# A change to a kernel

A Trainium2 kernel in raw Bass. Each change is traced through the code before it is run; then its result is given, and at the end why.

## The inputs

From the reference program:

~~~python
kernel_name = 'mk_seq_postln_d1_jaxref_r4_eec7fc'
_drawn_inputs = setup_inputs
def setup_inputs(seed: int=0):
    np.random.seed(seed)
    _w = jnp.asarray
    def _L0_attn_setup():
        import jax, jax.numpy as jnp
        import numpy as np
        B, T, C = (2, 512, 256)
        N_HEAD = 16
        HEAD_DIM = C // N_HEAD
        ATTN_MODE = 'local'
        LOCAL_ATTN_CTX = 64
        def build_mask(n, attn_mode, local_attn_ctx):
            i = jnp.arange(n)[:, None]
            j = jnp.arange(n)[None, :]
            causal = j <= i
            if attn_mode == 'all':
                return causal
            if attn_mode == 'local':
                return causal & (j >= i - local_attn_ctx)
            if attn_mode == 'strided':
                return causal & (j % local_attn_ctx == 0)
            raise ValueError(attn_mode)
        key = jax.random.key(seed)
        k1, k2, k3 = jax.random.split(key, 3)
        s = 0.02
        return {'x': jax.random.normal(k1, (B, T, C), dtype=jnp.float32), 'W_attn': jax.random.normal(k2, (C, 3 * C), dtype=jnp.float32) * s, 'b_attn': jnp.zeros((3 * C,), dtype=jnp.float32), 'W_proj': jax.random.normal(k3, (C, C), dtype=jnp.float32) * s, 'b_proj': jnp.zeros((C,), dtype=jnp.float32)}
    _L0_attn_in = _L0_attn_setup()
    def _L0_ffn_setup():
        import jax, jax.numpy as jnp
        import numpy as np
        LN_EPS = 1e-12
        key = jax.random.key(seed)
        ks = jax.random.split(key, 8)
        B, S, H, I, E = (4, 512, 256, 1024, 8)
        sH = 1.0 / np.sqrt(H)
        sI = 1.0 / np.sqrt(I)
        return {'hidden_states': jax.random.normal(ks[0], (B, S, H), dtype=jnp.float32), 'Wr': jax.random.uniform(ks[1], (E, H), jnp.float32, -sH, sH), 'W1': jax.random.uniform(ks[2], (E, H, I), jnp.float32, -sH, sH), 'b1': jax.random.uniform(ks[3], (E, I), jnp.float32, -sH, sH), 'Wo': jax.random.uniform(ks[4], (I, H), jnp.float32, -sI, sI), 'bo': jax.random.uniform(ks[5], (H,), jnp.float32, -sI, sI), 'gamma': jnp.ones((H,), jnp.float32), 'beta': jnp.zeros((H,), jnp.float32)}
    _L0_ffn_in = _L0_ffn_setup()
    _d = {'L0_attn_x': _L0_attn_in['x'], 'L0_attn_W_attn': _L0_attn_in['W_attn'], 'L0_attn_b_attn': _L0_attn_in['b_attn'], 'L0_attn_W_proj': _L0_attn_in['W_proj'], 'L0_attn_b_proj': _L0_attn_in['b_proj'], 'L0_ffn_Wr': _L0_ffn_in['Wr'], 'L0_ffn_W1': _L0_ffn_in['W1'], 'L0_ffn_b1': _L0_ffn_in['b1'], 'L0_ffn_Wo': _L0_ffn_in['Wo'], 'L0_ffn_bo': _L0_ffn_in['bo'], 'L0_ffn_gamma': _L0_ffn_in['gamma'], 'L0_ffn_beta': _L0_ffn_in['beta']}
    _x0 = _d['L0_attn_x']
    _d['L0_attn_x'] = jax.random.normal(jax.random.fold_in(jax.random.key(seed), 1), (2, 2048, 256), dtype=_x0.dtype)
    del _x0
    return _d
def setup_inputs(seed=0):
    import zlib
    import numpy as np
    out = dict(_drawn_inputs(seed))
    spreads = {'L0_attn_b_attn': (0.0, 0.1),
     'L0_attn_b_proj': (0.0, 0.1),
     'L0_ffn_gamma': (1.0, 0.2),
     'L0_ffn_beta': (0.0, 0.1)}
    factors = {'L0_attn_W_attn': 3.177, 'L0_ffn_b1': 8.0, 'L0_ffn_bo': 5.907}
    for name, (base, spread) in spreads.items():
        noise = np.random.default_rng([zlib.crc32(name.encode()), seed]).standard_normal(out[name].shape)
        drawn = base * np.exp(spread * noise) if base else spread * noise
        out[name] = jnp.asarray(drawn.astype(out[name].dtype))
    for name, factor in factors.items():
        out[name] = (out[name] * factor).astype(out[name].dtype)
    return out
~~~

## The kernel

This version passes the check below. Parts that the changes do not touch are left out, as marked.

~~~python
import concourse.bass as bass
from concourse import mybir
from contextlib import ExitStack
def attention_then_routed_ffn(
    nc: bass.Bass,
    x: bass.AP,
    w_attn: bass.AP,
    b_attn: bass.AP,
    w_proj: bass.AP,
    b_proj: bass.AP,
    w_router: bass.AP,
    w1: bass.AP,
    b1: bass.AP,
    w_out: bass.AP,
    b_out: bass.AP,
    gamma: bass.AP,
    beta: bass.AP,
    out: bass.AP,
):
    f32, f16, bf16 = mybir.dt.float32, mybir.dt.float16, mybir.dt.bfloat16
    i32, u32 = mybir.dt.int32, mybir.dt.uint32
    ALU = mybir.AluOpType
    ACT = mybir.ActivationFunctionType
    AX = mybir.AxisListType
    P = 128
    B, T, C = x.shape
    E, _, I = w1.shape
    N = B * T
    HEADS = 16
    HD = C // HEADS
    BLK = 64
    SCALE = float(HD) ** -0.5
    TILES = N // P
    SEQ = T // P
    CC = C // P
    CH = HEADS // CC
    PAIRS = CH // 2
    UNITS_T = CC * 2
    IC = I // P
    SLOT_TILES = TILES + E - 1
    REGION = N + P
    SLOTS = E * REGION + (E - 1) * P
    W_UP = 64.0
    W_DOWN = 1.0 / W_UP
    EPS_OUTER, EPS_FFN = 1e-5, 1e-12
    MASKED = -1e30
    ROW = C + 1
    NO_TOKEN = 1 << 20
    UNITS = E * CC
# ... lines 50 to 53 left out
    slots = nc.dram_tensor("slots", [SLOTS, ROW], f32, kind="Internal").ap()
    def wait(eng, sem, count):
        if not isinstance(count, int) or count > 0:
            eng.wait_ge(sem, count)
    ctx = ExitStack()
    with ctx:
        def sb(name, shape, dt):
            return ctx.enter_context(nc.sbuf_tensor(name, shape, dt))
        def sem(name):
            return ctx.enter_context(nc.semaphore(name))
# ... lines 64 to 74 left out
        bv = sb("bv", [P, C], f32)
        bp = sb("bp", [P, C], f32)
        bo = sb("bo", [P, C], f32)
        gam = sb("gam", [P, C], f32)
        bet = sb("bet", [P, C], f32)
        wr_in = sb("wr_in", [E, C], f32)
        wrT = sb("wrT", [P, CC, E], f32)
        b1_in = sb("b1_in", [E * IC, P], f32)
        b1T = sb("b1T", [P, E * IC], f32)
        ident = sb("ident", [P, P], f32)
        ident_b = sb("ident_b", [P, P], bf16)
        mask_q = sb("mask_q", [P, 2, P], bf16)
        minus1 = sb("minus1", [P, P], bf16)
        band = sb("band", [P, CH], f32)
        before = sb("before", [P, P], bf16)
        ones_b = sb("ones_b", [P, P], bf16)
        fill = sb("fill", [P, ROW], f32)
        power, zero, eps_outer, eps_ffn = (sb(n, [P, 1], f32) for n in ("power", "zero", "eps_outer", "eps_ffn"))
        xin = [sb(f"xin{k}", [P, C], f32) for k in range(2)]
        xres = [sb(f"xres{k}", [P, C], f32) for k in range(2)]
        xT = [sb(f"xT_{s}", [P, CC, P], f16) for s in ("hi", "lo")]
        q = sb("q", [P, 2, CC, 2, BLK], f16)
        qbd = [sb(f"qbd{k}", [P, 2, CC, 2, CH, BLK], f16) for k in range(2)]
        k_ = [sb(f"k{k}", [P, 2, CC, BLK + P], f16) for k in range(2)]
        v_cur = [sb(f"v_cur{k}", [P, HEADS, HD + 1], f32) for k in range(2)]
        v_mid = [sb(f"v_mid{k}", [P, HEADS, HD + 1], f32) for k in range(2)]
        mx = [sb(f"mx{k}", [P, PAIRS], f32) for k in range(2)]
        diag = [sb(f"diag{k}", [P, PAIRS, P], bf16) for k in range(2)]
        probs = [sb(f"probs{u}", [P, PAIRS, P], f32) for u in range(UNITS_T)]
        rden = sb("rden", [P, CC, 2 * PAIRS], f32)
        att = sb("att", [P, 2, CC, PAIRS, HD], f32)
        attT = [sb(f"attT_{s}", [P, 2, 2, BLK], f16) for s in ("hi", "lo")]
        y = sb("y", [P, C], f32)
        stats = sb("stats", [P, 6], f32)
        meanvar = sb("meanvar", [P, 2], f32)
        veps = sb("veps", [P, 1], f32)
        rstd = sb("rstd", [P, 1], f32)
        x1T = sb("x1T", [P, CC, P], f32)
        row = [sb(f"row{k}", [P, ROW], f32) for k in range(2)]
        two_tiles = sb("two_tiles", [P, 1], f32)
# ... lines 115 to 161 left out
        ps = ctx.enter_context(nc.psum_tensor("ps", [P, 8, 512], f32))
        ps_x = ps[:, 0, 0:CC * P].rearrange("p (k t) -> p k t", k=CC)
        ps_qk = ps[:, 0, :].rearrange("p (m t) -> p m t", m=2 * CC)
        ps_m = ps[:, 1, :]
        ps_rank = ps_m[:, C:C + 2 * E]
        ps_aT = ps_m[:, 0:C].rearrange("p (b e q) -> p e b q", b=2, e=2)
        ps_s = [ps[:, 2 + k, :] for k in range(2)]
        ps_t = [ps[:, 4 + k, :] for k in range(2)]
        ps_o = ps[:, 6:6 + CC, 0:2 * PAIRS * 2 * (HD + 1)].rearrange("p c (n o) -> p c n o", o=2 * (HD + 1))
        ps_h = [ps[:, 2 * k:2 * k + 2, :] for k in range(2)]
        ps_y = [ps[:, 4 + k, 0:C] for k in range(2)]
        ps_sx = [ps[:, 6 + k, 0:CC * P].rearrange("p (k t) -> p k t", k=CC) for k in range(2)]
        qkv_w_ld, attn_w_ld, ffn_w_ld = sem("qkv_w_ld"), sem("attn_w_ld"), sem("ffn_w_ld")
        xin_ld = [sem(f"xin_ld{k}") for k in range(2)]
        xres_ld = [sem(f"xres_ld{k}") for k in range(2)]
        w1_ld, fill_st, pad_st = sem("w1_ld"), sem("fill_st"), sem("pad_st")
        disp_st = [sem(f"disp_st{k}") for k in range(2)]
        consts_done, consts_step = sem("consts_done"), sem("consts_step")
        qbd_done = sem("qbd_done")
        whi_done, wlo_done = sem("whi_done"), sem("wlo_done")
        setupT_done, setupT_out = sem("setupT_done"), sem("setupT_out")
        xT_done, xh_done, xl_done = sem("xT_done"), sem("xh_done"), sem("xl_done")
        qk_done, qkh_done, qkl_done = sem("qk_done"), sem("qkh_done"), sem("qkl_done")
        kcar_done = sem("kcar_done")
        v_done, v_out, vlow_done, vhigh_done = sem("v_done"), sem("v_out"), sem("vlow_done"), sem("vhigh_done")
        s_done, mx_done, diag_done, st_done = sem("s_done"), sem("mx_done"), sem("diag_done"), sem("st_done")
        exp_done, pv_done = sem("exp_done"), sem("pv_done")
        rden_done, att_done, attT_done = sem("rden_done"), sem("att_done"), sem("attT_done")
        ah_done, al_done = sem("ah_done"), sem("al_done")
        proj_done, xrb_done, y_done = sem("proj_done"), sem("xrb_done"), sem("y_done")
        bn_done, mv_done, rstd_done = sem("bn_done"), sem("mv_done"), sem("rstd_done")
        x1_done, number_done, x1T_done, x1T_out = sem("x1_done"), sem("number_done"), sem("x1T_done"), sem("x1T_out")
        lg_done, lg_out = sem("lg_done"), sem("lg_out")
        w1h_done, w1l_done = sem("w1h_done"), sem("w1l_done")
        top_done, pick_done, first_done, onehot_done = sem("top_done"), sem("pick_done"), sem("first_done"), sem("onehot_done")
        rank_done, place_done, next_done, placed_done = sem("rank_done"), sem("place_done"), sem("next_done"), sem("placed_done")
        slotf_done, slot_done, pads_known = sem("slotf_done"), sem("slot_done"), sem("pads_known")
        table_step, bases_known, slots_known = sem("table_step"), sem("bases_known"), sem("slots_known")
# ... lines 200 to 211 left out
        QKV_LOADS, ATTN_LOADS, FFN_LOADS = 2, 4, 6
        N_CONSTS = 1
        def apart(eng):
            eng.wait_ge(attn_w_ld, 16 * ATTN_LOADS)
        def variant(t):
            if isinstance(t, int):
                return min(t % SEQ, 1)
            return (t % SEQ + (SEQ - 1)) // SEQ
        def walk_tokens(eng, body):
            body(-1, 1, -1, True, False, False, False)
            body(0, 0, 0, True, True, False, False)
            body(1, 1, 0, True, True, True, False)
            for t in range(2, 5):
                body(t, t % 2, t // 2, True, True, True, True)
            with eng.Fori(0, (TILES - 6) // 2) as i:
                body(2 * i + 5, 1, i + 2, True, True, True, True)
                body(2 * i + 6, 0, i + 3, True, True, True, True)
            body(TILES - 1, 1, (TILES - 1) // 2, False, True, True, True)
            body(TILES, 0, TILES // 2, False, False, True, True)
            body(TILES + 1, 1, TILES // 2, False, False, False, True)
        def walk_slots(eng, body):
            body(-2, 0, -1, True, False, False, False)
            body(-1, 1, -1, True, True, False, False)
            body(0, 0, 0, True, True, True, False)
            body(1, 1, 0, True, True, True, True)
            body(2, 0, 1, True, True, True, True)
            with eng.Fori(0, (SLOT_TILES - 5) // 2) as i:
                body(2 * i + 3, 1, i + 1, True, True, True, True)
                body(2 * i + 4, 0, i + 2, True, True, True, True)
            last = SLOT_TILES - 1
            body(last - 1, 1, (last - 1) // 2, False, True, True, True)
            body(last, 0, last // 2, False, False, True, True)
            body(last + 1, 1, (last + 1) // 2, False, False, False, True)
        block = ctx.enter_context(nc.Block())
        @block.sync
        def _(sp):
            sp.dma_start(xin[0][:, :], x_rows[0]).then_inc(xin_ld[0], 16)
            sp.dma_start(wa_in[:, :, :], w_attn.rearrange("(k p) n -> p k n", p=P)).then_inc(qkv_w_ld, 16)
            sp.dma_start(xin[1][:, :], x_rows[1]).then_inc(xin_ld[1], 16)
            sp.dma_start(bqk_in[:, :], b_attn[0:2 * C].unsqueeze(0)).then_inc(qkv_w_ld, 16)
            sp.dma_start(bv[:, :], b_attn[2 * C:3 * C].unsqueeze(0).broadcast_to([P, C])).then_inc(attn_w_ld, 16)
            for o in range(2):
                sp.dma_start(wp_in[:, o, :], w_proj.rearrange("(n o d) c -> o n d c", o=2, d=HD)[o])\
                    .then_inc(attn_w_ld, 16)
            sp.dma_start(bp[:, :], b_proj.unsqueeze(0).broadcast_to([P, C])).then_inc(attn_w_ld, 16)
            sp.wait_ge(consts_done, N_CONSTS)
            sp.dma_start(slots[E * REGION:SLOTS, :].rearrange("(j p) c -> p j c", p=P),
                         fill[:, :].unsqueeze(1).broadcast_to([P, E - 1, ROW])).then_inc(fill_st, 16)
            def body(t, p, hf):
                if not isinstance(t, int) or t + 2 < TILES:
                    wait(sp, xT_done, t + 1)
                    sp.dma_start(xin[p][:, :], x_rows[t + 2]).then_inc(xin_ld[p], 16)
                wait(sp, y_done, t - 1)
                sp.dma_start(xres[p][:, :], x_rows[t]).then_inc(xres_ld[p], 16)
                if p == 0:
                    wait(sp, w1l_done, 2 * hf)
                    sp.dma_start(w1_in[:, :], w1_units[hf]).then_inc(w1_ld, 16)
            for t in range(3):
                body(t, t % 2, t // 2)
            with sp.Fori(0, (TILES - 6) // 2) as i:
                body(2 * i + 3, 1, i + 1)
                body(2 * i + 4, 0, i + 2)
            for t in range(TILES - 3, TILES):
                body(t, t % 2, t // 2)
            sp.wait_ge(pads_known, 1)
            for e in range(E // 2):
                at = sp.value_load(pad_at[0:1, e:e + 1], min_val=0, max_val=SLOTS - P)
                sp.dma_start(slots[bass.ds(at, P), :], fill[:, :]).then_inc(pad_st, 16)
            sp.wait_ge(bases_known, 1)
            def rows_of(j, first, last):
                at = sp.value_load(base[0:1, bass.ds(j, 1)], min_val=0, max_val=SLOTS - P)
                return slots[bass.ds(at, P), first:last]
            sp.wait_ge(fill_st, 16)
            sp.wait_ge(pad_st, 16 * E)
            for k in range(2):
                sp.wait_ge(disp_st[k], 16 * TILES // 2)
            sp.dma_start(xa[0][:, :], rows_of(0, 0, C)).then_inc(xa_ld[0], 16)
            sp.dma_start(xa[1][:, :], rows_of(1, 0, C)).then_inc(xa_ld[1], 16)
            sp.dma_start(xr[0][:, :], rows_of(0, 0, C)).then_inc(xr_ld[0], 16)
            sp.wait_ge(sT_done, 1)
            sp.dma_start(xa[0][:, :], rows_of(2, 0, C)).then_inc(xa_ld[0], 16)
            def loads(j, p, hf):
                if not isinstance(j, int) or j + 3 < SLOT_TILES:
                    src = rows_of(j + 3, 0, C)
                    sp.wait_ge(sT_done, j + 2)
                    sp.dma_start(xa[1 - p][:, :], src).then_inc(xa_ld[1 - p], 16)
                if not isinstance(j, int) or j + 1 < SLOT_TILES:
                    src = rows_of(j + 1, 0, C)
                    wait(sp, xbe_done, j)
                    sp.dma_start(xr[1 - p][:, :], src).then_inc(xr_ld[1 - p], 16)
                src = rows_of(j, C - 1, ROW)
                wait(sp, number_out, j - 1)
                sp.dma_start(token[p][:, :], src).then_inc(token_ld[p], 16)
# ... lines 305 to 314 left out
        def _(pool):
            step = [0]
            def link(ins):
                step[0] += 1
                ins.then_inc(consts_step, 1)
                pool.wait_ge(consts_step, step[0])
            link(nc.gpsimd.memset(ident[:, :], 0.0))
            link(nc.gpsimd.affine_select(out=ident[:, :], in_=ident[:, :], compare_op=ALU.not_equal, fill=1.0,
                                         base=0, pattern=[[-1, P]], channel_multiplier=1))
            link(nc.gpsimd.tensor_copy(ident_b[:, :], ident[:, :]))
            link(nc.gpsimd.memset(fill[:, :], 0.0))
            link(nc.gpsimd.memset(fill[:, C:ROW], float(NO_TOKEN)))
            link(nc.gpsimd.memset(band[:, :], 1.0))
            link(nc.gpsimd.affine_select(out=band[:, :], in_=band[:, :], compare_op=ALU.is_ge, fill=0.0,
                                         base=0, pattern=[[-HD, CH]], channel_multiplier=1))
            link(nc.gpsimd.affine_select(out=band[:, :], in_=band[:, :], compare_op=ALU.is_ge, fill=0.0,
                                         base=HD - 1, pattern=[[HD, CH]], channel_multiplier=-1))
            nc.gpsimd.memset(bqk[:, :], 0.0)
            nc.gpsimd.memset(ones16[:, :], 1.0)
            link(nc.gpsimd.memset(mask_q[:, :, :], 0.0))
            for e in range(2):
                r = slice(BLK * e, BLK * e + BLK)
                for sign, base in ((1, 0), (-1, BLK)):
                    link(nc.gpsimd.affine_select(
                        out=mask_q[r, :, :], in_=mask_q[r, :, :], compare_op=ALU.is_ge, fill=MASKED,
                        base=base, pattern=[[0, 2], [sign, P]], channel_multiplier=-sign))
            link(nc.gpsimd.memset(mask_q[:, 0, 0:BLK], MASKED))
            nc.gpsimd.memset(minus1[:, :], -1.0)
            for k in range(2):
                nc.gpsimd.memset(v_cur[k][:, :, :], 1.0)
                nc.gpsimd.memset(v_mid[k][:, :, :], 1.0)
            nc.gpsimd.memset(k_[0][:, :, :, 0:BLK], 0.0)
            link(nc.gpsimd.memset(ones_b[:, :], 1.0))
            link(nc.gpsimd.affine_select(out=before[:, :], in_=ones_b[:, :], compare_op=ALU.is_ge, fill=0.0,
                                         base=-1, pattern=[[1, P]], channel_multiplier=-1))
            for k in range(2):
                nc.gpsimd.iota(row[k][:, C:ROW], pattern=[[0, 1]], base=k * P, channel_multiplier=1,
                               allow_small_or_imprecise_dtypes=True)
            for start in (next_slot[:, :], region_at[:, :]):
                nc.gpsimd.iota(start, pattern=[[REGION, E]], base=0, channel_multiplier=0,
# ... lines 355 to 364 left out
            pool.wait_ge(attn_w_ld, 16 * ATTN_LOADS)
            def body(t, p, hf, nxt, cur, prv, old):
                if cur:
                    pool.wait_ge(qkl_done, t + 1)
                    wait(pool, st_done, 4 * t)
                    nc.gpsimd.tensor_tensor(k_[1 - p][:, :, :, 0:BLK], k_[p][:, :, :, P:P + BLK],
                                            zero[:, :].unsqueeze(2).unsqueeze(3).broadcast_to([P, 2, CC, BLK]),
                                            ALU.add)\
                        .then_inc(kcar_done, 1)
                def diagonals(u):
                    pool.wait_ge(mx_done, 4 * t + u + 1)
                    wait(pool, st_done, 4 * t + u - 1)
                    nc.gpsimd.tensor_tensor(
                        diag[u % 2][:, :, :], ident_b[:, :].unsqueeze(1).broadcast_to([P, PAIRS, P]),
                        mx[u % 2][:, :].unsqueeze(2).broadcast_to([P, PAIRS, P]), ALU.mult).then_inc(diag_done, 1)
                if cur:
                    diagonals(0)
                if prv:
                    pool.wait_ge(xres_ld[1 - p], 16 * (hf + p))
                    nc.gpsimd.tensor_tensor(xres[1 - p][:, :], xres[1 - p][:, :], bp[:, :], ALU.add)\
                        .then_inc(xrb_done, 1)
                if cur:
                    diagonals(1)
                    diagonals(2)
                if prv:
                    pool.wait_ge(mv_done, t)
                    wait(pool, x1_done, t - 1)
                    nc.gpsimd.tensor_tensor(veps[:, :], meanvar[:, 1:2], eps_outer[:, :], ALU.add)\
                        .then_inc(veps_done, 1)
                    pool.wait_ge(veps_done, t)
                    nc.gpsimd.tensor_tensor(rstd[:, :], veps[:, :], power[:, :], ALU.pow).then_inc(rstd_done, 1)
                if cur:
                    diagonals(3)
                if prv and not (isinstance(t, int) and t < 3):
                    wait(pool, disp_st[1 - p], 16 * (hf + p - 1))
                    wait(pool, number_done, t - 3)
                    nc.gpsimd.tensor_tensor(row[1 - p][:, C:ROW], row[1 - p][:, C:ROW], two_tiles[:, :], ALU.add)\
                        .then_inc(number_done, 1)
                if old:
                    if not prv:
                        pool.wait_ge(number_done, t - 3)
                    apart(pool)
                    pool.wait_ge(slot_done, t - 1)
                    pool.wait_ge(x1_done, t - 1)
                    nc.gpsimd.indirect_dma_start(
                        out=slots, out_offset=bass.IndirectOffsetOnAxis(ap=slot_of[p][:, :], axis=0),
                        in_=row[p][:, :], in_offset=None, bounds_check=SLOTS - 1, oob_is_err=False)\
                        .then_inc(disp_st[p], 16)
            walk_tokens(pool, body)
            pool.wait_ge(ffn_w_ld, 16 * FFN_LOADS)
            def body3(j, p, hf, load, up, down, norm):
                if norm:
                    pool.wait_ge(mva_done, j)
                    wait(pool, z_done, j - 1)
                    nc.gpsimd.tensor_tensor(ve_a[:, :], mv_a[:, 1:2], eps_ffn[:, :], ALU.add)\
                        .then_inc(vea_done, 1)
                    pool.wait_ge(vea_done, j)
                    nc.gpsimd.tensor_tensor(rs_a[:, :], ve_a[:, :], power[:, :], ALU.pow)\
                        .then_inc(rsa_done, 1)
                if down:
                    pool.wait_ge(xr_ld[p], 16 * (hf + 1))
                    wait(pool, y2_done, j - 1)
                    nc.gpsimd.tensor_tensor(xbo[p], xr[p][:, :], bo[:, :], ALU.add).then_inc(xbo_done, 1)
                    wait(pool, z_done, j - 1)
                    nc.gpsimd.tensor_tensor(xbe[p], xr[p][:, :], bet[:, :], ALU.add).then_inc(xbe_done, 1)
                if norm:
                    pool.wait_ge(mvb_done, j)
# ... lines 432 to 448 left out
        def _(act):
# ... lines 450 to 459 left out
            def later_weights():
                act.wait_ge(setupT_done, 1)
                nc.scalar.activation(wrT[:, :, :], ps[:, 1, 0:CC * E].rearrange("p (k e) -> p k e", k=CC), ACT.Copy)
                nc.scalar.activation(b1T[:, :], ps[:, 1, P:P + E * IC], ACT.Copy).then_inc(setupT_out, 1)
                act.wait_ge(attn_w_ld, 16 * ATTN_LOADS)
                nc.scalar.activation(wp[0][:, :, :], wp_in[:, :, :], ACT.Copy, scale=W_UP).then_inc(whi_done, 1)
                act.wait_ge(ffn_w_ld, 16 * FFN_LOADS)
                nc.scalar.activation(wo[0][:, :, :], wo_in[:, :, :], ACT.Copy, scale=W_UP).then_inc(whi_done, 1)
            def body(t, p, hf, nxt, cur, prv, old):
                if old:
                    act.wait_ge(lg_done, t - 1)
# ... lines 471 to 476 left out
                if prv:
# ... lines 478 to 480 left out
                    piece, cols = hf + p - 1, slice((1 - p) * I // 2, (2 - p) * I // 2)
                    act.wait_ge(w1_ld, 16 * (hf + p))
                    nc.scalar.activation(w1s[0][:, piece, cols], w1_in[:, cols], ACT.Copy, scale=W_UP)\
                        .then_inc(w1h_done, 1)
                if nxt:
                    act.wait_ge(qk_done, t + 2)
                    wait(act, st_done, 4 * t)
                    wait(act, kcar_done, t)
                    wait(act, qbd_done, t + 1)
# ... lines 490 to 495 left out
                def exps(u):
                    act.wait_ge(st_done, 4 * t + u + 1)
                    wait(act, pv_done, 4 * t + u - 3)
                    nc.scalar.activation(probs[u][:, :, :], ps_t[u % 2].rearrange("p (a q) -> p a q", a=PAIRS),
                                         ACT.Exp, scale=SCALE).then_inc(exp_done, 1)
# ... lines 501 to 517 left out
            walk_tokens(act, body)
            def body3(j, p, hf, load, up, down, norm):
                if load:
                    act.wait_ge(sT_done, j + 3)
                    wait(act, h_done, 2 * j + 2)
                    nc.scalar.activation(sT[p][0][:, :, :], ps_sx[p], ACT.Copy).then_inc(sh_done, 1)
                if up:
                    e = act.value_load(expert[0:1, bass.ds(j + 1, 1)], min_val=0, max_val=E - 1)
                    wait(act, hl_done, 2 * j)
                    for half in range(2):
                        act.wait_ge(h_done, 2 * j + 3 + half)
                        ics = range(half * IC // 2, (half + 1) * IC // 2)
                        for ic in ics:
                            col = (ic % (IC // 2)) * P
                            last = nc.scalar.activation(
                                g[1 - p][:, ic, :], ps_h[1 - p][:, half, col:col + P], ACT.Gelu,
                                bias=b1T[:, bass.ds(e * IC + ic, 1)], scale=W_DOWN)
                        last.then_inc(g_done, 1)
                        act.wait_ge(g_done, 2 * j + 3 + half)
                        wait(act, ffn_done, j)
                        nc.scalar.activation(h[1 - p][0][:, ics[0]:ics[-1] + 1, :],
                                             g[1 - p][:, ics[0]:ics[-1] + 1, :], ACT.Copy).then_inc(hh_done, 1)
            act.wait_ge(pads_known, 1)
            for e in range(E // 2, E):
                at = act.value_load(pad_at[0:1, e:e + 1], min_val=0, max_val=SLOTS - P)
                act.dma_start(slots[bass.ds(at, P), :], fill[:, :]).then_inc(pad_st, 16)
            nc.scalar.activation(table_in[:, :], zero[0:1, :], ACT.Gelu)
            act.wait_ge(slots_known, 1)
            walk_slots(act, body3)
        @block.vector
        def _(dve):
            dve.wait_ge(whi_done, 1)
            nc.vector.scalar_tensor_tensor(wa[1][:, :, :], wa_in[:, :, :], W_UP, wa[0][:, :, :],
                                           ALU.mult, ALU.subtract).then_inc(wlo_done, 1)
            dve.wait_ge(whi_done, 2)
            nc.vector.scalar_tensor_tensor(bqk[32:33, :], bqk_in[:, :], W_UP, bqk[0:1, :],
                                           ALU.mult, ALU.subtract).then_inc(wlo_done, 1)
            def later_weights():
                dve.wait_ge(whi_done, 3)
                nc.vector.scalar_tensor_tensor(wp[1][:, :, :], wp_in[:, :, :], W_UP, wp[0][:, :, :],
                                               ALU.mult, ALU.subtract).then_inc(wlo_done, 1)
                dve.wait_ge(whi_done, 4)
                nc.vector.scalar_tensor_tensor(wo[1][:, :, :], wo_in[:, :, :], W_UP, wo[0][:, :, :],
                                               ALU.mult, ALU.subtract).then_inc(wlo_done, 1)
            def body(t, p, hf, nxt, cur, prv, old):
                def maxima(u):
                    dve.wait_ge(s_done, 4 * t + u + 1)
                    wait(dve, diag_done, 4 * t + u - 1)
                    nc.vector.tensor_reduce(mx[u % 2][:, :], ps_s[u % 2].rearrange("p (a k) -> p a k", k=P),
                                            AX.X, ALU.max).then_inc(mx_done, 1)
                def spread(s):
                    for n in range(CH):
                        last = nc.vector.tensor_scalar(
                            qbd[1 - p][:, s, :, :, n, :].rearrange("p c b q -> p (c b) q"),
                            q[:, s, :, :, :].rearrange("p c b q -> p (c b) q"), band[:, n:n + 1], None, ALU.mult)
                    return last
# ... lines 574 to 596 left out
                if old:
                    dve.wait_ge(top_done, t - 1)
                    nc.vector.scalar_tensor_tensor(pick[:, :], logits[:, :], top[:, :], desc[:, :],
                                                   ALU.is_equal, ALU.mult).then_inc(pick_done, 1)
                if nxt:
                    dve.wait_ge(xh_done, t + 2)
# ... lines 603 to 625 left out
                if nxt:
                    dve.wait_ge(qkh_done, t + 2)
                    wait(dve, st_done, 4 * t)
                    wait(dve, kcar_done, t)
                    wait(dve, qbd_done, t + 1)
# ... lines 631 to 636 left out
                if prv:
# ... lines 638 to 640 left out
                    nc.vector.scalar_tensor_tensor(y[:, :], ps_m[:, 0:C], W_DOWN, xres[1 - p][:, :],
                                                   ALU.mult, ALU.add).then_inc(y_done, 1)
                if old:
                    dve.wait_ge(rank_done, t - 1)
# ... lines 645 to 651 left out
                if old:
                    dve.wait_ge(place_done, t - 1)
                    dve.wait_ge(onehot_done, t - 1)
                    nc.vector.tensor_tensor(placed[:, :], place[:, :], onehot[:, :], ALU.mult).then_inc(placed_done, 1)
                if prv:
                    dve.wait_ge(y_done, t)
# ... lines 658 to 662 left out
                if old:
                    dve.wait_ge(placed_done, t - 1)
                    nc.vector.tensor_reduce(slot_f[:, :], placed[:, :], AX.X, ALU.add).then_inc(slotf_done, 1)
                if cur:
                    maxima(3)
                if old:
                    apart(dve)
                    dve.wait_ge(slotf_done, t - 1)
                    wait(dve, disp_st[p], 16 * (hf - 1))
                    nc.vector.tensor_copy(slot_of[p][:, :], slot_f[:, :]).then_inc(slot_done, 1)
                if nxt:
                    spread(0)
                if prv:
                    dve.wait_ge(rstd_done, t)
                    wait(dve, x1T_done, t - 2)
                    wait(dve, disp_st[1 - p], 16 * (hf + p - 1))
                    nc.vector.tensor_scalar(row[1 - p][:, 0:C], y[:, :], meanvar[:, 0:1], rstd[:, :],
                                            ALU.subtract, ALU.mult).then_inc(x1_done, 1)
                if nxt:
                    dve.wait_ge(qkl_done, t + 2)
# ... lines 683 to 689 left out
                    nc.vector.scalar_tensor_tensor(
                        v_cur[1 - p][:, :, 0:HD], ps_m[:, 0:C].rearrange("p (h d) -> p h d", h=HEADS), W_DOWN,
                        bv[:, :].rearrange("p (h d) -> p h d", h=HEADS), ALU.mult, ALU.add).then_inc(v_out, 1)
                if isinstance(t, int) and t < 0:
                    later_weights()
            walk_tokens(dve, body)
            step = [0]
            def link(ins):
                step[0] += 1
                ins.then_inc(table_step, 1)
                dve.wait_ge(table_step, step[0])
# ... lines 701 to 717 left out
            nc.vector.tensor_copy(expert[:, :], expert_f[:, :]).then_inc(slots_known, 1)
            def body3(j, p, hf, load, up, down, norm):
                def split(j, buf, half):
                    a, b = half * IC // 2, (half + 1) * IC // 2
                    dve.wait_ge(hh_done, 2 * j + 1 + half)
                    wait(dve, ffn_done, j - 1)
                    nc.vector.tensor_tensor(h[buf][1][:, a:b, :], g[buf][:, a:b, :], h[buf][0][:, a:b, :],
                                            ALU.subtract).then_inc(hl_done, 1)
                if norm:
# ... lines 727 to 729 left out
                    nc.vector.scalar_tensor_tensor(y2, ps_y[1 - p], W_DOWN, xbo[1 - p],
                                                   ALU.mult, ALU.add).then_inc(y2_done, 1)
                    dve.wait_ge(y2_done, j)
                    nc.vector.bn_stats(stats_a[:, :], y2).then_inc(bna_done, 1)
# ... lines 734 to 744 left out
                if norm:
                    dve.wait_ge(mva_done, j)
                    wait(dve, z_done, j - 1)
                    nc.vector.scalar_tensor_tensor(ng, y2, mv_a[:, 0:1], gam[:, :],
                                                   ALU.subtract, ALU.mult).then_inc(ng_done, 1)
                    dve.wait_ge(rsa_done, j)
                    dve.wait_ge(ng_done, j)
                    dve.wait_ge(xbe_done, j)
                    wait(dve, fin_done, j - 1)
                    nc.vector.scalar_tensor_tensor(z, ng, rs_a[:, :], xbe[1 - p],
                                                   ALU.mult, ALU.add).then_inc(z_done, 1)
                    dve.wait_ge(z_done, j)
                    nc.vector.bn_stats(stats_b[:, :], z).then_inc(bnb_done, 1)
# ... lines 758 to 763 left out
                if norm:
                    apart(dve)
                    dve.wait_ge(token_ld[1 - p], 16 * (hf + p))
                    wait(dve, out_st[1 - p], 16 * (hf + p - 1))
                    nc.vector.tensor_copy(token_i[1 - p][:, :], token[1 - p][:, 1:2]).then_inc(number_out, 1)
                if norm:
                    dve.wait_ge(rsb_done, j)
                    wait(dve, out_st[1 - p], 16 * (hf + p - 1))
                    nc.vector.tensor_scalar(fin[1 - p], z, mv_b[:, 0:1], rs_b[:, :],
                                            ALU.subtract, ALU.mult).then_inc(fin_done, 1)
            walk_slots(dve, body3)
        @block.tensor
        def _(pe):
            mm = nc.tensor.matmul
            def product(dst, left, right, start=True, stop=True):
                terms = [(l, r) for k in range(len(left)) for l, r in
                         ((left[k][0], right[k][0]), (left[k][1], right[k][0]), (left[k][0], right[k][1]))]
                for n, (l, r) in enumerate(terms):
                    last = mm(dst, l, r, start=start and n == 0, stop=stop and n == len(terms) - 1)
                return last
            pe.wait_ge(consts_done, N_CONSTS)
            def setup_transposes():
                pe.wait_ge(ffn_w_ld, 16 * FFN_LOADS)
                for k in range(CC):
                    nc.tensor.transpose(ps[:, 1, k * E:(k + 1) * E], wr_in[:, k * P:(k + 1) * P], ident[0:E, 0:E])
                nc.tensor.transpose(ps[:, 1, P:P + E * IC], b1_in[:, :], ident[0:E * IC, 0:E * IC])\
                    .then_inc(setupT_done, 1)
            def body(t, p, hf, nxt, cur, prv, old):
                var = variant(t) if cur else 0
                def mask(b):
                    return mask_q[:, bass.ds(var, 1), :].rearrange("p a k -> p (a k)") if b == 0 else mask_q[:, 1, :]
                def scores(u):
                    c, b = u // 2, u % 2
                    if u == 0:
                        pe.wait_ge(qbd_done, t + 1)
                        wait(pe, kcar_done, t)
                    wait(pe, mx_done, 4 * t + u - 1)
                    mm(ps_s[u % 2].rearrange("p (a k) -> p a k", a=PAIRS), ident_b[:, :],
                       mask(b).unsqueeze(1).broadcast_to([P, PAIRS, P]),
                       start=True, stop=False, skip_group_check=True)
                    for a in range(PAIRS):
                        last = mm(ps_s[u % 2][:, a * P:(a + 1) * P],
                                  qbd[p][:, 0, c, b, 2 * a:2 * a + 2, :].rearrange("p e q -> p (e q)"),
                                  k_[p][:, 0, c, BLK * b:BLK * b + P],
                                  start=False, stop=a == PAIRS - 1, skip_group_check=True)
                    last.then_inc(s_done, 1)
                def scores_t(u):
                    c, b = u // 2, u % 2
                    wait(pe, exp_done, 4 * t + u - 1)
                    mm(ps_t[u % 2].rearrange("p (a q) -> p a q", a=PAIRS), mask(b),
                       ident_b[:, :].unsqueeze(1).broadcast_to([P, PAIRS, P]),
                       start=True, stop=False, skip_group_check=True)
                    for klo, qlo in ((0, 0), (1, 0), (0, 1)):
                        mm(ps_t[u % 2], k_[p][:, klo, c, BLK * b:BLK * b + P],
                           qbd[p][:, qlo, c, b, :, :].rearrange("p h q -> p (h q)"),
                           start=False, stop=False, skip_group_check=True)
                def less_maxima(u):
                    pe.wait_ge(diag_done, 4 * t + u + 1)
                    mm(ps_t[u % 2], minus1[:, :], diag[u % 2][:, :, :].rearrange("p a q -> p (a q)"),
                       start=False, stop=True, skip_group_check=True).then_inc(st_done, 1)
                def values(u):
                    c, b = u // 2, u % 2
                    pe.wait_ge(exp_done, 4 * t + u + 1)
                    if u == 0:
                        pe.wait_ge(vhigh_done, t + 1)
                        wait(pe, vlow_done, t)
                        wait(pe, att_done, t)
                    for a in range(PAIRS):
                        h0 = CH * c + 2 * a
                        last = mm(ps_o[:, c, b * PAIRS + a, :], probs[u][:, a, :],
                                  (v_cur if b else v_mid)[p][:, h0:h0 + 2, :].rearrange("p h d -> p (h d)"),
                                  start=True, stop=True)
                    last.then_inc(pv_done, 1)
                if cur:
                    scores(0)
                if old:
                    pe.wait_ge(x1T_out, t - 1)
                    if cur:
                        pe.wait_ge(v_out, t + 1)
                    for k in range(CC):
                        last = mm(ps_m[:, 0:E], x1T[:, k, :], wrT[:, k, :], start=k == 0, stop=k == CC - 1)
                    last.then_inc(lg_done, 1)
                if nxt:
                    pe.wait_ge(xin_ld[1 - p], 16 * (hf + p + 1))
                    wait(pe, x1T_out, t - 1)
                    for k in range(CC):
                        last = nc.tensor.transpose(ps_x[:, k, :], xin[1 - p][:, k * P:(k + 1) * P], ident[:, :])
                    last.then_inc(xT_done, 1)
                if cur:
# ... lines 853 to 876 left out
                if old:
# ... lines 878 to 882 left out
                    mm(ps_rank[:, 0:E], before[:, :], onehot[:, :], start=True, stop=True)
                    mm(ps_rank[:, E:2 * E], ones_b[:, :], onehot[:, :], start=True, stop=True).then_inc(rank_done, 1)
                if prv:
                    pe.wait_ge(al_done, t)
# ... lines 887 to 912 left out
                if prv:
                    pe.wait_ge(x1_done, t)
                    wait(pe, qkl_done, t + 2 if nxt else 0)
                    for k in range(CC):
                        last = nc.tensor.transpose(ps_x[:, k, :], row[1 - p][:, k * P:(k + 1) * P], ident[:, :])
# ... lines 918 to 921 left out
            TURNS = 17
            def body3(j, p, hf, load, up, down, norm):
                if load:
                    pe.wait_ge(xa_ld[p], 16 * (hf + 2))
                    wait(pe, sl_done, j + 1)
                    for k in range(CC):
# ... lines 928 to 932 left out
                def weights(s, k, ic):
                    return w1s[s][:, bass.ds(e * CC + k, 1), ic * P:(ic + 1) * P].rearrange("p a i -> p (a i)")
                if down:
                    wait(pe, y2_done, j - 1)
                def output(first, last):
                    for n in range(first, last):
                        ic, (hs, ws) = n // 3, ((0, 0), (1, 0), (0, 1))[n % 3]
                        if n in (0, 3 * IC // 2):
                            pe.wait_ge(hl_done, 2 * j + 1 + (n > 0))
                        ins = mm(ps_y[p], h[p][hs][:, ic, :], wo[ws][:, ic, :], start=n == 0, stop=n == 3 * IC - 1)
                        if n == 3 * IC - 1:
                            ins.then_inc(ffn_done, 1)
# ... lines 945 to 963 left out
_INS = ['L0_attn_x', 'L0_attn_W_attn', 'L0_attn_b_attn', 'L0_attn_W_proj', 'L0_attn_b_proj', 'L0_ffn_Wr',
        'L0_ffn_W1', 'L0_ffn_b1', 'L0_ffn_Wo', 'L0_ffn_bo', 'L0_ffn_gamma', 'L0_ffn_beta']
_OUTS = [((2, 2048, 256), 'float32')]
def kernel(**inputs):
# ... lines 968 to 973 left out
    for name in _INS:
        a = _np.ascontiguousarray(inputs[name])
        arrays[f"in_{name}_dram"] = a
        args.append(nc.dram_tensor(f"in_{name}_dram", a.shape, _mybir.dt.from_np(a.dtype), kind="ExternalInput").ap())
    for i, (shape, dtype) in enumerate(_OUTS):
        dt = _mybir.dt.from_np(_np.dtype(dtype))
        args.append(nc.dram_tensor(f"out_{i}_dram", shape, dt, kind="ExternalOutput").ap())
# ... lines 981 to 985 left out
~~~

## The check

Each version is built for the chip and then run in the instruction-level simulator with its race detector on. The run must end, and the outputs must be finite and agree with the reference within bounds. A version can fail by a data race, a semaphore race, a deadlock, NaN or inf, wrong values, a read of memory that it has not written, or a refusal by the build. The simulator fills memory that was never written with NaN and refuses most reads of bytes that still belong to an earlier tile. The race detector takes semaphore waits and drains, with what follows from them, as order. Queue order serves between TensorE's matmuls and transposes, except in the row-tile case below; on another engine it does not order a compute instruction's write after an earlier compute instruction's read, whatever the distance. It also counts as data races, when nothing orders them, two engines on one PSUM bank and 32-partition quadrant, reads included; two matmuls from different row tiles of one tiling mode into one bank and quadrant; and two Pool instructions in which different Q7 cores both read or both write the same 16 partitions, the cores being counted from each operand's start partition. A wait on an engine's compute instruction covers its earlier compute instructions. Most reads of SBUF or PSUM bytes last written under another tensor's name are refused, padding included.

## Change 1, to the kernel above

~~~diff
--- before.py
+++ after.py
@@ -84,7 +84,8 @@
         ident = sb("ident", [P, P], f32)
         ident_b = sb("ident_b", [P, P], bf16)
         mask_q = sb("mask_q", [P, 2, P], bf16)
-        minus1 = sb("minus1", [P, P], bf16)
+        mask_k = sb("mask_k", [P, 2, 2, P], bf16)
+        eye64 = sb("eye64", [P, BLK], bf16)
         band = sb("band", [P, CH], f32)
         before = sb("before", [P, P], bf16)
         ones_b = sb("ones_b", [P, P], bf16)
@@ -99,7 +100,7 @@
         v_cur = [sb(f"v_cur{k}", [P, HEADS, HD + 1], f32) for k in range(2)]
         v_mid = [sb(f"v_mid{k}", [P, HEADS, HD + 1], f32) for k in range(2)]
         mx = [sb(f"mx{k}", [P, PAIRS], f32) for k in range(2)]
-        diag = [sb(f"diag{k}", [P, PAIRS, P], bf16) for k in range(2)]
+        diag = [sb(f"diag{k}", [P, 2, PAIRS, BLK], bf16) for k in range(2)]
         probs = [sb(f"probs{u}", [P, PAIRS, P], f32) for u in range(UNITS_T)]
         rden = sb("rden", [P, CC, 2 * PAIRS], f32)
         att = sb("att", [P, 2, CC, PAIRS, HD], f32)
@@ -174,7 +175,7 @@
         qkv_w_ld, attn_w_ld, ffn_w_ld = sem("qkv_w_ld"), sem("attn_w_ld"), sem("ffn_w_ld")
         xin_ld = [sem(f"xin_ld{k}") for k in range(2)]
         xres_ld = [sem(f"xres_ld{k}") for k in range(2)]
-        w1_ld, fill_st, pad_st = sem("w1_ld"), sem("fill_st"), sem("pad_st")
+        w1_ld, fill_st, pad_st, pad2_st = sem("w1_ld"), sem("fill_st"), sem("pad_st"), sem("pad2_st")
         disp_st = [sem(f"disp_st{k}") for k in range(2)]
         consts_done, consts_step = sem("consts_done"), sem("consts_step")
         qbd_done = sem("qbd_done")
@@ -184,7 +185,7 @@
         qk_done, qkh_done, qkl_done = sem("qk_done"), sem("qkh_done"), sem("qkl_done")
         kcar_done = sem("kcar_done")
         v_done, v_out, vlow_done, vhigh_done = sem("v_done"), sem("v_out"), sem("vlow_done"), sem("vhigh_done")
-        s_done, mx_done, diag_done, st_done = sem("s_done"), sem("mx_done"), sem("diag_done"), sem("st_done")
+        s_done, mx_done, diaglow_done, diag_done, st_done = sem("s_done"), sem("mx_done"), sem("diaglow_done"), sem("diag_done"), sem("st_done")
         exp_done, pv_done = sem("exp_done"), sem("pv_done")
         rden_done, att_done, attT_done = sem("rden_done"), sem("att_done"), sem("attT_done")
         ah_done, al_done = sem("ah_done"), sem("al_done")
@@ -282,7 +283,8 @@
                 at = sp.value_load(base[0:1, bass.ds(j, 1)], min_val=0, max_val=SLOTS - P)
                 return slots[bass.ds(at, P), first:last]
             sp.wait_ge(fill_st, 16)
-            sp.wait_ge(pad_st, 16 * E)
+            sp.wait_ge(pad_st, 16 * (E // 2))
+            sp.wait_ge(pad2_st, 16 * (E // 2))
             for k in range(2):
                 sp.wait_ge(disp_st[k], 16 * TILES // 2)
             sp.dma_start(xa[0][:, :], rows_of(0, 0, C)).then_inc(xa_ld[0], 16)
@@ -338,8 +340,15 @@
                     link(nc.gpsimd.affine_select(
                         out=mask_q[r, :, :], in_=mask_q[r, :, :], compare_op=ALU.is_ge, fill=MASKED,
                         base=base, pattern=[[0, 2], [sign, P]], channel_multiplier=-sign))
-            link(nc.gpsimd.memset(mask_q[:, 0, 0:BLK], MASKED))
-            nc.gpsimd.memset(minus1[:, :], -1.0)
+            nc.gpsimd.memset(mask_q[:, 0, 0:BLK], MASKED)
+            nc.gpsimd.tensor_tensor(eye64[:, :], ident[:, 0:BLK], ident[:, BLK:P], ALU.add)
+            link(nc.gpsimd.memset(mask_k[:, :, :, :], -1.0))
+            for e in range(2):
+                r = slice(BLK * (1 - e), BLK * (1 - e) + BLK)
+                link(nc.gpsimd.tensor_copy(mask_k[r, e, :, :], mask_q[r, :, :]))
+                for k in range(2):
+                    link(nc.gpsimd.tensor_copy(diag[k][r, e, :, :],
+                                               eye64[r, :].unsqueeze(1).broadcast_to([BLK, PAIRS, BLK])))
             for k in range(2):
                 nc.gpsimd.memset(v_cur[k][:, :, :], 1.0)
                 nc.gpsimd.memset(v_mid[k][:, :, :], 1.0)
@@ -374,11 +383,19 @@
                 def diagonals(u):
                     pool.wait_ge(mx_done, 4 * t + u + 1)
                     wait(pool, st_done, 4 * t + u - 1)
-                    nc.gpsimd.tensor_tensor(
-                        diag[u % 2][:, :, :], ident_b[:, :].unsqueeze(1).broadcast_to([P, PAIRS, P]),
-                        mx[u % 2][:, :].unsqueeze(2).broadcast_to([P, PAIRS, P]), ALU.mult).then_inc(diag_done, 1)
+                    wait(pool, diag_done, 4 * t + u)
+                    for e in range(2):
+                        r = slice(BLK * e, BLK * e + BLK)
+                        if e == 1:
+                            pool.wait_ge(diaglow_done, 4 * t + u + 1)
+                        nc.gpsimd.tensor_tensor(
+                            diag[u % 2][r, e, :, :], eye64[r, :].unsqueeze(1).broadcast_to([BLK, PAIRS, BLK]),
+                            mx[u % 2][r, :].unsqueeze(2).broadcast_to([BLK, PAIRS, BLK]), ALU.mult)\
+                            .then_inc(diag_done if e else diaglow_done, 1)
                 if cur:
                     diagonals(0)
+                if cur:
+                    pool.wait_ge(diag_done, 4 * t + 1)
                 if prv:
                     pool.wait_ge(xres_ld[1 - p], 16 * (hf + p))
                     nc.gpsimd.tensor_tensor(xres[1 - p][:, :], xres[1 - p][:, :], bp[:, :], ALU.add)\
@@ -386,6 +403,9 @@
                 if cur:
                     diagonals(1)
                     diagonals(2)
+                if cur:
+                    diagonals(3)
+                    pool.wait_ge(diag_done, 4 * t + 4)
                 if prv:
                     pool.wait_ge(mv_done, t)
                     wait(pool, x1_done, t - 1)
@@ -393,8 +413,6 @@
                         .then_inc(veps_done, 1)
                     pool.wait_ge(veps_done, t)
                     nc.gpsimd.tensor_tensor(rstd[:, :], veps[:, :], power[:, :], ALU.pow).then_inc(rstd_done, 1)
-                if cur:
-                    diagonals(3)
                 if prv and not (isinstance(t, int) and t < 3):
                     wait(pool, disp_st[1 - p], 16 * (hf + p - 1))
                     wait(pool, number_done, t - 3)
@@ -540,7 +558,7 @@
             act.wait_ge(pads_known, 1)
             for e in range(E // 2, E):
                 at = act.value_load(pad_at[0:1, e:e + 1], min_val=0, max_val=SLOTS - P)
-                act.dma_start(slots[bass.ds(at, P), :], fill[:, :]).then_inc(pad_st, 16)
+                act.dma_start(slots[bass.ds(at, P), :], fill[:, :]).then_inc(pad2_st, 16)
             nc.scalar.activation(table_in[:, :], zero[0:1, :], ACT.Gelu)
             act.wait_ge(slots_known, 1)
             walk_slots(act, body3)
@@ -810,17 +828,19 @@
                 def scores_t(u):
                     c, b = u // 2, u % 2
                     wait(pe, exp_done, 4 * t + u - 1)
-                    mm(ps_t[u % 2].rearrange("p (a q) -> p a q", a=PAIRS), mask(b),
-                       ident_b[:, :].unsqueeze(1).broadcast_to([P, PAIRS, P]),
-                       start=True, stop=False, skip_group_check=True)
                     for klo, qlo in ((0, 0), (1, 0), (0, 1)):
                         mm(ps_t[u % 2], k_[p][:, klo, c, BLK * b:BLK * b + P],
                            qbd[p][:, qlo, c, b, :, :].rearrange("p h q -> p (h q)"),
-                           start=False, stop=False, skip_group_check=True)
+                           start=klo + qlo == 0, stop=False, skip_group_check=True)
                 def less_maxima(u):
+                    b = u % 2
                     pe.wait_ge(diag_done, 4 * t + u + 1)
-                    mm(ps_t[u % 2], minus1[:, :], diag[u % 2][:, :, :].rearrange("p a q -> p (a q)"),
-                       start=False, stop=True, skip_group_check=True).then_inc(st_done, 1)
+                    for e in range(2):
+                        left = mask_k[:, e, bass.ds(var, 1), :].rearrange("p a k -> p (a k)") if b == 0 \
+                            else mask_k[:, e, 1, :]
+                        last = mm(ps_t[u % 2].rearrange("p (a e q) -> p a e q", a=PAIRS, e=2)[:, :, e, :], left,
+                                  diag[u % 2][:, e, :, :], start=False, stop=True, skip_group_check=True)
+                    last.then_inc(st_done, 1)
                 def values(u):
                     c, b = u // 2, u % 2
                     pe.wait_ge(exp_done, 4 * t + u + 1)
~~~

### Trace

1. The diff, hunk by hunk.
- `minus1` goes; `mask_k` [128,2,2,128] bf16 and `eye64` [128,64] bf16 come.
- `diag` becomes [128,2,4,64] bf16, still 512 elements per partition.
- New semaphore `pad2_st`.
- New semaphore `diaglow_done`.
- Sync waits for `pad_st` and `pad2_st` at 64 each instead of `pad_st` at 128.
- Pool setup: the `link` on `memset(mask_q[:, 0, 0:BLK], MASKED)` is dropped; `eye64`, `mask_k` and half of each `diag` are written.
- `diagonals`: two 64-partition instructions, waits on `diag_done` and `diaglow_done`; a new wait after `diagonals(0)`.
- `diagonals(3)` moves before the `veps`/`rstd` block, followed by a wait on `diag_done`.
- The old `diagonals(3)` call goes.
- ScalarE pad stores increment `pad2_st`.
- `scores_t` loses the mask matmul; `less_maxima` becomes two strided matmuls into `ps_t` (banks 4, 5).

2. Setup order on Pool. The `mask_q` memset and the `eye64` add carry no increment. The next instruction is `link(memset(mask_k, -1.0))`, which waits for its own completion, and the check says a wait on an engine's compute instruction covers its earlier compute instructions. The copies that read `mask_q[r]` and `eye64[r]` follow that wait. The last linked `affine_select` precedes the memset, and `ident` was linked long before the add. The three neighbours all start at partition 0 on different tensors, so core k serves partitions 16k..16k+15 in each. Every later 64-partition copy is linked. This closes.

3. Written bytes. `mask_k` is fully memset under its name. For `diag[k]`, setup writes e=0 on partitions 64..127 and e=1 on partitions 0..63. `diagonals` writes e=0 on 0..63 and e=1 on 64..127. `less_maxima(u)` reads all 128 partitions after `diag_done >= 4t+u+1`, an increment on the e=1 instruction, which itself waited for the e=0 one. All bytes are written before the first read.

4. Values. For e=0, rows 0..63 of `mask_k[:,0]` are -1 and meet mx·eye, giving -mx[q,a]. Rows 64..127 hold `mask_q[64:128]` and meet eye, giving mask[q,k]. The two halves of `mask_q` come from the same `affine_select` arguments on slices `r`, and the passing code used partition 64e+q for query q of either head, so both halves hold one mask. `eye64` is ident[p,j]+ident[p,64+j], an identity on each half. The e=1 case mirrors it. The sum equals the old mask minus maximum.

5. PSUM flags. `start=klo + qlo == 0` is true only for (0,0), whose matmul writes all 512 columns of the bank on 128 partitions. The Trainium skill, "PSUM — Partial Sum Buffer", states that a write sets the written-bits of its columns and later unflagged matmuls add there. Both strided matmuls therefore accumulate. All operands span 128 partitions, so one row tile and queue order apply. The wait `exp_done >= 4t+u-1` stays in front of the first write.

6. Q7 cores. The e=1 instruction starts at partition 64, so cores 0..3 touch partitions 64..127. The e=0 one is ordered before it by `diaglow_done >= 4t+u+1`. The next `diagonals` waits `diag_done >= 4t+u`; after u=0 comes `diag_done >= 4t+1` before the `xres` add; after u=3 comes `diag_done >= 4t+4`. The `xres` add (start 0, all partitions) is followed by e=0 of u=1, the same mapping, and then e=1 of u=1. That instruction waits on e=0 of u=1, which covers the earlier add. The same cover holds for the `k_` carry before u=0. At t=0 the counts are 1..4, at t=31 they are 125..128, each semaphore gaining four per tile. No unordered pair remains.

7. Pad semaphores. E=8: Sync issues four stores (64), ScalarE four (64). The waits match, and each semaphore has one issuing queue.

8. Does moving `diagonals(3)` ahead of `rstd` form a cycle? Take t=1, the first trip with `cur` and `prv`. Pool `diagonals(3)` waits `mx_done >= 8` and `st_done >= 6`. `rstd_done` reaches 1 only after `diag_done >= 8` and `mv_done >= 1`.
- VectorE order, as printed: the `y` write, `dve.wait_ge(y_done, t)` with statistics lines left out, `maxima(3)`, `spread(0)`, then `dve.wait_ge(rstd_done, t)`. So `maxima(3)` precedes the `rstd` wait in VectorE's queue. It waits `s_done >= 8` and `diag_done >= 6`; the latter comes from `diagonals(1)`, earlier on Pool.
- `s_done >= 8` needs `scores(3)` on TensorE, and `st_done >= 6` needs `less_maxima(1)`. A cycle exists only if one of these sits behind something needing `rstd_done >= t`. The consumer of `rstd` is the `row` write (`x1_done` reaching t), which VectorE issues after `maxima(3)`. In the passing version anything depending on `x1_done >= t` cannot precede `scores(3)`, since VectorE would then stall at `maxima(3)` before producing `x1_done`.
- `less_maxima(1)`: `diagonals(2)`, already before `rstd` in the old order, waits only `st_done >= 4t+1`. The new need is 4t+2. If `less_maxima(1)` stood after `pe.wait_ge(x1_done, t)` the new order would hang. Lines 853 to 876, 887 to 912 and 918 to 921 are left out, so the call position is not shown. The printed `pe.wait_ge(x1_done, t)` block is followed by only four omitted lines, which must also hold the increment and the walk call.
- `rstd_done` has no printed waiter other than VectorE's, and `veps_done` only Pool's own.
The printed lines show no cycle.

9. `meanvar` and `rstd` hazards are unchanged: the block keeps `mv_done >= t` and `x1_done >= t-1`. `diag` overwrite keeps `st_done >= 4t+u-1`, the reader of the same buffer two units back; `st_done` sits on the last of the two matmuls, and the Trainium skill, "TensorE: Matmul & The Clock Gate", states that matmuls complete in program order. VectorE's overwrite of `mx` waits `diag_done >= 4t+u-1`, which covers both halves. At t=32 and 33 `cur` is false and none of the new waits run.

10. Operands. The `eye64` add has fp32 inputs and bf16 output in SBUF on Pool, with equal start partitions. In `diagonals` both inputs and the output start at 64e. The stationary `mask_k` slice with `bass.ds(var, 1)` mirrors the former `mask(b)` stationary in shape, [128,128] bf16. The output [128,4,64] with stride 128 matches the moving [128,4,64], 256 columns inside one bank. Both matmuls set `stop=True`; the PSUM page states the last flag has no effect, and `skip_group_check=True` is given. SBUF grows by 1024+128-256 = 896 bytes per partition; the total cannot be formed, as allocations are left out.

11. Weighing. No printed line yields a certain fault. The riskiest new access is the partition-64 Pool write to `diag`, closed by `pool.wait_ge(diaglow_done, 4 * t + u + 1)` before it and the `diag_done` waits after it. The residual risks are a hang from the moved `diagonals(3)` and the semaphore or SBUF budget, both resting on omitted lines. The version is expected to pass.

Verdict before the run: it passes the check (chance of passing: 77 in 100).

### Result

The version failed with a data race.

~~~text
RaceCondition: Serialization hazard (Pool instruction with Q7 core 4 reading SBUF partitions 64-79 then Pool instruction with Q7 core 0 reading SBUF partitions 64-79): the earlier instruction completes at semaphore $111 >= 16 and engine Pool has only waited for $111 >= 0 when the current instruction issues; two Q7 cores both reading, or both writing, the same 16 SBUF partitions at the same time can corrupt data and hang the Pool engine (seen on trn2 hardware). Make the Pool engine wait for the earlier instruction's completion before it issues the current one.
Earlier instruction:
I-841 :  PL DMACopy out=[dt.float32@slots_set:[[257, 34688], [1, 257]]] in=[dt.float32@row0_set:[[257, 128], [1, 257]], dt.int32@slot_of0_set:[[1, 128], [1, 1]], R[Pool_val_34687_839]] queue=qPoolDynamic mode=Copy oob_is_err=False cce_op=AluOpType.bypass single_packet=False ant_dge_precooked=False  update:S[disp_st0]+=16
Current instruction:
I-850 :  PL TensorTensor wait:S[diaglow_done]>=13 out=[dt.bfloat16@diag0_set+33024:[[512, 64], [1, 256]]] in=[dt.bfloat16@eye64_set+4096:[[64, 64], [0, 4], [1, 64]], dt.float32@mx0_set+256:[[4, 64], [1, 4], [0, 64]]] op=AluOpType.mult  update:S[diag_done]++1
~~~

## Trying a fix

The message pairs the Pool indirect DMA that reads `row[0]` and `slot_of[0]` with the e=1 `tensor_tensor` of `diagonals`. The value 13 on `diaglow_done` is 4t+u+1 at t=3, u=0. The DMA is the first on `disp_st[0]`, issued at the end of body t=2. It counts cores from partition 0, so core 4 has partitions 64-79; change 1's slice `r` starts at 64, giving them to core 0. Waits on `diaglow_done` or `diag_done` do not cover DMA completion, and body 3 waits for `disp_st` only after all four `diagonals`. Step 6 omitted this DMA. Body t must await body t-1's DMA first: `disp_st[1 - p]` at 16 * (hf + p - 1). Before `diagonals(0)`, one wait protects all four units.

~~~diff
--- before.py
+++ after.py
@@ -394,4 +394,5 @@
                             .then_inc(diag_done if e else diaglow_done, 1)
                 if cur:
+                    wait(pool, disp_st[1 - p], 16 * (hf + p - 1))
                     diagonals(0)
                 if cur:
~~~

The counts are 16 at t=3 and t=4, then 32 at t=5 and t=6; through t=2 the count is at most zero and `wait` emits nothing. Each names the latest dispatch DMA, already issued, so the wait should add no cycle. The next DMA follows `diag_done >= 4t+4`, closing the reverse order. No memory or semaphore is added. The remaining risk is a later fault, in the pad or slot phase, hidden by this stop at t=3. Chance of passing: 88 in 100.

The patched version passed the check.

The run confirms that with `wait(pool, disp_st[1 - p], 16 * (hf + p - 1))` ahead of `diagonals(0)` the whole check passes; the patched version was not run on a chip. This cures the fault and keeps all of change 1. It orders slightly more than needed: the e=0 half starts at partition 0 and could still overlap the scatter, which it now may not. The same wait could instead stand just before the e=1 instruction of u=0, which would leave the e=0 half free to overlap the scatter.

## Why change 1 failed

The deciding rule comes from the check and the message: two different Q7 cores must not both read, or both write, the same 16 partitions in two unordered Pool instructions, and an indirect DMA issued by Pool counts as one of the two. It completes at its own semaphore, and the waits on `diaglow_done` and `diag_done` do not cover that.

Before change 1 the printed Pool compute operands of the loop all started at partition 0. The same core then served the same partitions as in the scatter, so the late `disp_st[1 - p]` wait was enough.

The message reports corruption and hangs from this hazard on trn2, so a chip is at risk.

The trace in hindsight. Step 6 went wrong at "No unordered pair remains." It applied the right rule to the right instruction but listed only compute neighbours: the other half of `diagonals`, the `xres` add and the `k_` carry. No step visited the end of the previous trip, where `if old:` issues `indirect_dma_start(...)` on Pool. Walking t=2 into t=3 would have shown it.

Step 11 is false in calling the partition-64 write "closed by" the `diaglow_done` and `diag_done` waits; these order it only against compute instructions and the scatter that follows. Its "No printed line yields a certain fault" is false too: the scatter and that write are both printed, with no wait on the scatter's semaphore between them. The counts in steps 6 and 7 hold. The residual risks named in step 11, the moved `diagonals(3)` and the budgets, are the same in the patched version and raised nothing in the check.

To carry over. When a change moves the start partition of a Pool operand, list every Pool instruction that may be in flight beside it, indirect DMAs from the previous loop trip included. Where a different Q7 core would read the same 16 partitions in both, or write them in both, check that the later instruction waits for the earlier one's completion, which for the DMA here meant its own semaphore.
